# Pairwise top-k attention, then gated FFN, differential attention and gated FFN

A Trainium2 kernel in Tile, and a series of changes to it. Each change is traced through the code, then its result is given.

For each of four batches `phase_a` normalizes the input and projects it on TensorE; `pair_tile` then forms pairwise scores on VectorE, TensorE and ScalarE, and `topk_tile` picks 51 keys a row and gathers them by indirect DMA. `out_a` follows, then `ffn` and `attn_b` as generators, which `run` drives alone or interleaved, with their weights and most of their activations split into two float16 parts. SBUF holds `const` and `pairs` throughout, `init` until `ictx.close()`, and `ffn` after that; the PSUM tags `z`, `pz`, `sim` and `acc` take 3, 2, 1 and 2 of the eight banks. The tiles of a tag share its `bufs` slots, and the framework derives semaphore waits from the tiles that instructions read and write.

## The inputs

The reference program's inputs, by name, type and shape:

~~~text
L0_attn_a_x: float32 [4, 512, 512]
L0_attn_a_gamma: float32 [512]
L0_attn_a_beta: float32 [512]
L0_attn_a_W1: float32 [128, 512]
L0_attn_a_b1: float32 [128]
L0_attn_a_W2: float32 [64, 128]
L0_attn_a_b2: float32 [64]
L0_attn_a_W3: float32 [1, 64]
L0_attn_a_b3: float32 [1]
L0_attn_a_Wqkv: float32 [192, 512]
L0_attn_a_bqkv: float32 [192]
L0_attn_a_Wout: float32 [512, 64]
L0_attn_a_bout: float32 [512]
L0_attn_b_W_attn: float32 [512, 1536]
L0_attn_b_W_proj: float32 [512, 512]
L0_attn_b_lambda_q1: float32 [512]
L0_attn_b_lambda_k1: float32 [512]
L0_attn_b_lambda_q2: float32 [512]
L0_attn_b_lambda_k2: float32 [512]
L0_ffn_w_gate_up: float32 [4096, 512]
L0_ffn_w_down: float32 [512, 2048]
~~~

## The kernel

This version passes the check below.

~~~python
from contextlib import ExitStack
import numpy as np
import concourse.bass as bass
import concourse.tile as tile
from concourse import bass_isa, mybir
from concourse._compat import with_exitstack
from concourse.masks import make_identity
F32 = mybir.dt.float32
F16 = mybir.dt.float16
I32 = mybir.dt.int32
U32 = mybir.dt.uint32
AF = mybir.ActivationFunctionType
ALU = mybir.AluOpType
AX = mybir.AxisListType
PSUM = bass.MemoryType.PSUM
DRAM = bass.MemoryType.DRAM
RED = bass_isa.ReduceOp
B, S, D = 4, 512, 512
NT = S // 128
KK = D // 128
INTER = 2048
NC = INTER // 128
TOPK = 51
ROUNDS = (TOPK + 7) // 8
GROUPS = (13, 13, 13, 12)
EPS = 1e-5
SX = 2.0 ** 10
PK_G, PK_B, PK_B1, PK_B2, PK_W3, PK_B3, PK_M1, PK_M2, PK_N = 0, 4, 8, 9, 10, 11, 12, 13, 14
@with_exitstack
def hybrid_block(ctx: ExitStack, tc: tile.TileContext, I, out, stage=99):
    nc = tc.nc
    V, A, P, T, SP = nc.vector, nc.scalar, nc.gpsimd, nc.tensor, nc.sync
    ps = ctx.enter_context(tc.tile_pool(name="ps", bufs=3, space=PSUM))
    dram = ctx.enter_context(tc.tile_pool(name="dram", bufs=1, space=DRAM))
    cpool = ctx.enter_context(tc.tile_pool(name="const", bufs=1))
    pp = ctx.enter_context(tc.tile_pool(name="pairs", bufs=2))
    ictx = ctx.enter_context(ExitStack())
    ip = ictx.enter_context(tc.tile_pool(name="init", bufs=1))
    def const(name, shape, dt=F32, pool=None):
        return (pool or cpool).tile(shape, dt, name=name, tag=name)
    def zt(name):
        return ps.tile([128, 512], F32, name=name, tag="z", bufs=3)
    def pzt(name):
        return ps.tile([128, 512], F32, name=name, tag="pz", bufs=2)
    def simt(name):
        return ps.tile([128, 512], F32, name=name, tag="sim", bufs=1)
    def acct(name):
        return ps.tile([128, 512], F32, name=name, tag="acc", bufs=2)
    def ibig(name, shape=(128, NT, D)):
        return ip.tile(list(shape), F32, name=name, tag="ibig", bufs=5)
    def wtmp(name):
        return ip.tile([128, 512], F32, name=name, tag="wtmp", bufs=8)
    def mm(o, l, r, st, sp):
        T.matmul(o, l, r, start=st, stop=sp)
    ident = const("ident", [128, 128])
    make_identity(nc, ident)
    half = const("half", [128, 8])
    P.memset(half, 0.5)
    nhalf = const("nhalf", [128, 8])
    P.memset(nhalf, -0.5)
    ebase = const("ebase", [128, 2])
    P.memset(ebase, float(np.float32(np.e)))
    ones = const("ones", [128, 32])
    P.memset(ones, 1.0)
    pk = const("pk", [128, PK_N])
    SP.dma_start(pk, I["pk"])
    w1t = const("w1t", [128, KK, 128], pool=ip)
    SP.dma_start(w1t, I["w1t"])
    wqkv = const("wqkv", [128, KK, 192], pool=ip)
    SP.dma_start(wqkv, I["wqkv"])
    bqkv = const("bqkv", [128, 192], pool=ip)
    SP.dma_start(bqkv, I["bqkv"].to_broadcast([128, 192]))
    wout = const("wout", [65, D])
    SP.dma_start(wout, I["wout"])
    w2t = const("w2t", [128, 64])
    SP.dma_start(w2t, I["w2t"])
    xa_d = [dram.tile([128, NT, D], F32, name=f"xa{b}", tag=f"xa{b}") for b in range(B)]
    kv_d = [dram.tile([S, 128], F32, name=f"kv{b}", tag=f"kv{b}") for b in range(B)]
    wf_d = [dram.tile([128, 2, 1536], F16, name=f"wf{c}", tag=f"wf{c}") for c in range(NC)]
    wx_d = [dram.tile([128, 2, 2, 512], F16, name=f"wx{c}", tag=f"wx{c}") for c in range(8)]
    pw = const("pw", [128, 5])
    ipw = const("ipw", [128, 5])
    sc = const("sc", [128, 16])
    s_gu, s_d, s_a, s_p, s_w = (sc[:, i : i + 1] for i in range(5))
    c_tanh, c_down, c_exp, c_proj, c_kv, w_up, w_dn = (sc[:, i : i + 1] for i in range(5, 12))
    w2s = const("w2s", [128, 2, 64], F16)
    def pow2(dst, src, n):
        P.partition_all_reduce(dst, src, 128, RED.max)
        P.tensor_tensor(dst, dst, half[:, 0:n], ALU.pow)
        V.tensor_scalar(dst, dst, 1e-18, None, ALU.max)
        V.tensor_scalar(dst.bitcast(I32), dst.bitcast(I32), 0x7F800000, None, ALU.bitwise_and)
    ab1 = const("ab1", [128, 1], pool=ip)
    def prep_w2():
        b1 = pk[:, PK_B1 : PK_B1 + 1]
        V.scalar_tensor_tensor(ab1, b1, -1.0, b1, ALU.mult, ALU.max)
        j2 = ip.tile([128, 64], F32, name="j2", tag="j2", bufs=1)
        n1 = const("n1", [128, 1], pool=ip)
        A.activation(j2, w2t, AF.Square, accum_out=n1)
        pow2(pw[:, 4:5], n1, 1)
        V.reciprocal(ipw[:, 4:5], pw[:, 4:5])
        V.tensor_scalar(s_w, ipw[:, 4:5], 2.0 ** 12, None, ALU.mult)
        V.tensor_scalar(w_up, ipw[:, 4:5], 2.0 ** 26, None, ALU.mult)
        V.tensor_scalar(w_dn, pw[:, 4:5], 2.0 ** -26, None, ALU.mult)
        wn = ip.tile([128, 64], F32, name="w2n", tag="j2", bufs=1)
        V.tensor_scalar(wn, w2t, s_w, -1.0, ALU.mult, ALU.mult)
        V.tensor_copy(w2s[:, 0, :], wn)
        V.tensor_tensor(w2s[:, 1, :], wn, w2s[:, 0, :], ALU.subtract)
    def prep_scales():
        n2 = const("n2", [128, 68], pool=ip)
        loads = [I["wgu"][t * 128 : (t + 1) * 128] for t in range(32)]
        loads += [I["wdn"][t * 128 : (t + 1) * 128, q * 512 : (q + 1) * 512] for t in range(4) for q in range(4)]
        loads += [I["wat"][t * 128 : (t + 1) * 128] for t in range(12)]
        loads += [I["wpr"][t * 128 : (t + 1) * 128] for t in range(4)]
        for i, src in enumerate(loads):
            w = wtmp(f"wn{i}")
            SP.dma_start(w, src)
            A.activation(w, w, AF.Square, accum_out=n2[:, i : i + 1])
        V.tensor_reduce(n2[:, 64:68], n2[:, 32:48].rearrange("p (t q) -> p t q", q=4), AX.X, ALU.add)
        nm = const("nm4", [128, 4], pool=ip)
        for k, (lo, hi) in enumerate(((0, 32), (64, 68), (48, 60), (60, 64))):
            V.tensor_reduce(nm[:, k : k + 1], n2[:, lo:hi], AX.X, ALU.max)
        pow2(pw[:, 0:4], nm, 4)
        V.reciprocal(ipw[:, 0:4], pw[:, 0:4])
        for k, e in enumerate((9, 12, 9, 12)):
            V.tensor_scalar(sc[:, k : k + 1], ipw[:, k : k + 1], 2.0 ** e, None, ALU.mult)
        p = [pw[:, i : i + 1] for i in range(4)]
        V.tensor_scalar(c_tanh, p[0], 2.0 ** -20, None, ALU.mult)
        V.tensor_scalar(c_down, p[0], p[0], 2.0 ** -16, ALU.mult, ALU.mult)
        V.tensor_scalar(c_down, c_down, p[1], None, ALU.mult)
        V.tensor_scalar(c_proj, p[2], p[3], 2.0 ** -21, ALU.mult, ALU.mult)
        V.tensor_scalar(c_proj, c_proj, 0.8, None, ALU.mult)
    def prep_lambda():
        dt_ = ip.tile([128, 2], F32, name="ldot", tag="ldot", bufs=1)
        for i in range(2):
            lv = [wtmp(f"lam{i}_{j}") for j in range(2)]
            for j in range(2):
                k = 2 * j + i
                SP.dma_start(lv[j], I["lam"][:, k * D : (k + 1) * D].to_broadcast([128, D]))
            V.tensor_tensor(lv[0], lv[0], lv[1], ALU.mult)
            V.tensor_reduce(dt_[:, i : i + 1], lv[0], AX.X, ALU.add)
        ev = ip.tile([128, 2], F32, name="lexp", tag="lexp", bufs=1)
        P.tensor_tensor(ev, ebase, dt_, ALU.pow)
        lm = ip.tile([128, 4], F32, name="lmv", tag="lmv", bufs=1)
        lam, nlam, mx, ic = (lm[:, i : i + 1] for i in range(4))
        V.tensor_tensor(lam, ev[:, 0:1], ev[:, 1:2], ALU.subtract)
        V.tensor_scalar(lam, lam, 0.2, None, ALU.add)
        V.tensor_scalar(nlam, lam, -1.0, None, ALU.mult)
        V.tensor_tensor(mx, lam, nlam, ALU.max)
        V.tensor_scalar(mx, mx, 1.0, None, ALU.max)
        V.reciprocal(ic, mx)
        V.scalar_tensor_tensor(c_kv, pk[:, PK_M2 : PK_M2 + 1], nlam, pk[:, PK_M1 : PK_M1 + 1], ALU.mult, ALU.add)
        V.tensor_scalar(c_kv, c_kv, ic, 2.0 ** -15, ALU.mult, ALU.mult)
        V.tensor_scalar(c_exp, pw[:, 2:3], pw[:, 2:3], 2.0 ** -12, ALU.mult, ALU.mult)
        V.tensor_scalar(c_exp, c_exp, mx, None, ALU.mult)
    def prep_split():
        jobs = [(I["wf"][c, :, q * 512 : (q + 1) * 512], wf_d[c][:, :, q * 512 : (q + 1) * 512], s_d if q == 2 else s_gu)
                for c in range(NC) for q in range(3)]
        jobs += [(I["wx"][:, c, :], wx_d[c // 2][:, :, c % 2, :], s_a if c < 12 else s_p) for c in range(16)]
        for i, (src, dst, s) in enumerate(jobs):
            w = wtmp(f"wr{i}")
            SP.dma_start(w, src)
            o = ip.tile([128, 2, 512], F16, name=f"ws{i}", tag="ws", bufs=6)
            A.activation(o[:, 0, :], w, AF.Copy, scale=s)
            V.scalar_tensor_tensor(o[:, 1, :], w, s, o[:, 0, :], ALU.mult, ALU.subtract)
            SP.dma_start(dst, o)
    def layernorm(pool, name, src, dst, tiles, scale=1.0, on_act=False):
        n, t0 = len(tiles), tiles[0]
        st = pool.tile([128, n, 6], F32, name=name + "st", tag="lnst", bufs=2)
        mv = pool.tile([128, n, 2], F32, name=name + "mv", tag="lnmv", bufs=2)
        rs = pool.tile([128, 3, n], F32, name=name + "rs", tag="lnrs", bufs=2)
        for i, t in enumerate(tiles):
            V.bn_stats(st[:, i, :], src[:, t, :])
        for i in range(n):
            V.bn_aggr(mv[:, i, :], st[:, i, :])
        V.tensor_scalar(rs[:, 0, :], mv[:, :, 1], EPS, scale ** -2.0, ALU.add, ALU.mult)
        P.tensor_tensor(rs[:, 1, :], rs[:, 0, :], nhalf[:, 0:n], ALU.pow)
        if on_act:
            V.scalar_tensor_tensor(rs[:, 2, :], mv[:, :, 0], -1.0, rs[:, 1, :], ALU.mult, ALU.mult)
        for i, t in enumerate(tiles):
            if on_act:
                A.activation(dst[:, t, :], src[:, t, :], AF.Identity, scale=rs[:, 1, i : i + 1], bias=rs[:, 2, i : i + 1])
            else:
                V.tensor_scalar(dst[:, t, :], src[:, t, :], mv[:, i, 0:1], rs[:, 1, i : i + 1], ALU.subtract, ALU.mult)
    st_a = {}
    def phase_a(b):
        x = ibig(f"x{b}")
        SP.dma_start(x, I["x"][b].rearrange("(t p) d -> p t d", p=128))
        xl = ibig(f"xl{b}")
        layernorm(ip, f"ln0_{b}", x, xl, range(NT))
        V.tensor_tensor(x, x, xl, ALU.add)
        SP.dma_start(xa_d[b], x)
        layernorm(ip, f"ln1_{b}", xl, xl, range(NT), on_act=True)
        xn = ibig(f"xnT{b}", (128, KK, S))
        for k in range(KK):
            tp = zt(f"xt{b}_{k}")
            for t in range(NT):
                T.transpose(tp[:, t * 128 : (t + 1) * 128], xl[:, t, k * 128 : (k + 1) * 128], ident)
            A.activation(xn[:, k, :], tp, AF.Identity, scale=pk[:, PK_G + k : PK_G + k + 1], bias=pk[:, PK_B + k : PK_B + k + 1])
        hp = zt(f"hp{b}")
        for k in range(KK):
            mm(hp, w1t[:, k, :], xn[:, k, :], k == 0, k == KK - 1)
        m1 = ip.tile([128, 8], F32, name=f"hm{b}", tag="hm", bufs=2)
        V.tensor_reduce(m1[:, 0:1], hp, AX.X, ALU.max, apply_absolute_value=True)
        V.tensor_tensor(m1[:, 0:1], m1[:, 0:1], ab1, ALU.add)
        P.partition_all_reduce(m1[:, 1:2], m1[:, 0:1], 128, RED.max)
        V.tensor_scalar(m1[:, 1:2], m1[:, 1:2], 1e-18, None, ALU.max)
        V.tensor_scalar(m1[:, 1:2].bitcast(I32), m1[:, 1:2].bitcast(I32), 0x7F800000, None, ALU.bitwise_and)
        V.reciprocal(m1[:, 2:3], m1[:, 1:2])
        V.tensor_scalar(m1[:, 3:4], m1[:, 2:3], 2.0 ** 14, None, ALU.mult)
        V.tensor_scalar(m1[:, 4:5], m1[:, 2:3], w_up, pk[:, PK_B2 : PK_B2 + 1], ALU.mult, ALU.mult)
        V.tensor_scalar(m1[:, 5:6], m1[:, 1:2], w_dn, pk[:, PK_W3 : PK_W3 + 1], ALU.mult, ALU.mult)
        V.tensor_scalar(m1[:, 6:7], m1[:, 3:4], pk[:, PK_B1 : PK_B1 + 1], None, ALU.mult)
        ht = ibig(f"ht{b}", (128, 2, 2, S))
        hc, tr = ht[:, 0], ht[:, 1]
        A.activation(hc[:, 0, :], hp, AF.Copy, scale=m1[:, 3:4])
        A.activation(hc[:, 1, :], hp, AF.Identity, scale=m1[:, 3:4], bias=m1[:, 6:7])
        V.tensor_scalar(tr.bitcast(I32), hc.bitcast(I32), -8192, None, ALU.bitwise_and)
        hw = pp.tile([128, 2, S], F32, name=f"hw{b}", tag="hw", bufs=4)
        hv = hw.bitcast(F16).rearrange("p a (n t) -> p a n t", t=2)
        A.copy(hv[:, :, :, 1], tr)
        V.tensor_tensor(hv[:, :, :, 0], hc, tr, ALU.subtract)
        zp = zt(f"zp{b}")
        av = hw[:, 1, :].bitcast(F16).rearrange("p (g s k t) -> p g s k t", s=2, k=16, t=2)
        for n, (w, t) in enumerate(((0, 0), (1, 1), (0, 1))):
            for s in range(2):
                mm(zp[64 * s : 64 * s + 64, 0:256], w2s[:, w, :], av[:, :, s, :, t], n == 0, n == 2)
        zb = pp.tile([128, 256], F32, name=f"zb{b}", tag="zb", bufs=4)
        V.tensor_scalar(zb, zp[:, 0:256], -1.0, m1[:, 4:5], ALU.mult, ALU.add)
        w3 = pp.tile([128, 47], F32, name=f"w3{b}", tag="w3", bufs=4)
        P.memset(w3, 0.0)
        V.tensor_copy(w3[0:64, 15:16], m1[0:64, 5:6])
        V.tensor_copy(w3[64:128, 31:32], m1[64:128, 5:6])
        q = pp.tile([128, NT, 64], F32, name=f"q{b}", tag="q", bufs=4)
        kv = ip.tile([128, NT, 128], F32, name=f"kvs{b}", tag="kv", bufs=2)
        for t in range(NT):
            qp = zt(f"qp{b}_{t}")
            for k in range(KK):
                mm(qp[:, 0:192], xn[:, k, t * 128 : (t + 1) * 128], wqkv[:, k, :], k == 0, k == KK - 1)
            V.tensor_tensor(q[:, t, :], qp[:, 0:64], bqkv[:, 0:64], ALU.add)
            V.tensor_tensor(kv[:, t, :], qp[:, 64:192], bqkv[:, 64:192], ALU.add)
        SP.dma_start(kv_d[b].rearrange("(t p) e -> p t e", p=128), kv)
        st_a[b] = (hw, zb, w3, q)
    sims = {}
    def pair_tile(b, it):
        free = b == 0
        hw, zb, w3, _ = st_a[b]
        sim = simt(f"sim{b}_{it}")
        for k in range(16):
            rr = []
            for g in range(4):
                i1 = it * 128 + g * 32 + k
                m = pp.tile([128, 2, S], F32, name=f"m{b}_{i1}", tag="m", bufs=3)
                V.tensor_scalar(m[:, 0, :], hw[:, 0, :], hw[:, 1, i1 : i1 + 1], None, ALU.min)
                V.tensor_scalar(m[:, 1, :], hw[:, 0, :], hw[:, 1, i1 + 16 : i1 + 17], None, ALU.min)
                mv = m.bitcast(F16).rearrange("p a (n t) -> p a n t", t=2)
                z = zt(f"z{b}_{i1}") if free and g % 2 else pzt(f"z{b}_{i1}")
                for n, (w, t) in enumerate(((0, 0), (1, 1), (0, 1))):
                    for s in range(2):
                        mm(z[64 * s : 64 * s + 64, :], w2s[:, w, :], mv[:, s, :, t], n == 0, n == 2)
                r = pp.tile([128, S], F32, name=f"r{b}_{i1}", tag="r", bufs=5)
                c = it * 64 + g * 16 + k
                A.activation(r, z, AF.Relu, bias=zb[:, c : c + 1])
                rr.append(r)
            for g in range(4):
                mm(sim[32 * g : 32 * g + 32, :], w3[:, 15 - k : 47 - k], rr[g], k == 0, k == 15)
        s = pp.tile([128, S], F32, name=f"sims{b}_{it}", tag="sims", bufs=2)
        A.activation(s, sim, AF.Identity, bias=pk[:, PK_B3 : PK_B3 + 1])
        dg = s[:, it * 128 : (it + 1) * 128]
        P.affine_select(dg, dg, [[-1, 128]], ALU.not_equal, 0.0, base=0, channel_multiplier=1)
        sims[b, it] = s
    aos = {}
    def topk_tile(b, it):
        s = sims.pop((b, it))
        idx = pp.tile([128, 8 * ROUNDS], U32, name=f"idx{b}_{it}", tag="idx")
        vm = pp.tile([128, 8 * ROUNDS], F32, name=f"vm{b}_{it}", tag="vm")
        for r in range(ROUNDS):
            sl = slice(8 * r, 8 * r + 8)
            V.max(vm[:, sl], s)
            V.max_index(idx[:, sl], vm[:, sl], s)
            if r + 1 < ROUNDS:
                V.match_replace(s, vm[:, sl], s, -3.0e38)
        q = st_a[b][3][:, it, :]
        sc_ = pp.tile([128, TOPK, 32], F32, name=f"sc{b}_{it}", tag="sc", bufs=1)
        gs = []
        lo = 0
        for gi, n in enumerate(GROUPS):
            g = pp.tile([128, 13, 128], F32, name=f"g{b}_{it}_{gi}", tag="g", bufs=5)
            for j in range(n):
                P.indirect_dma_start(
                    g[:, j, :], None, kv_d[b], bass.IndirectOffsetOnAxis(ap=idx[:, lo + j : lo + j + 1], axis=0))
            V.tensor_tensor(g[:, :n, 0:64], g[:, :n, 0:64], q.unsqueeze(1).to_broadcast([128, n, 64]), ALU.mult)
            V.tensor_tensor(sc_[:, lo : lo + n, :], g[:, :n, 0:32], g[:, :n, 32:64], ALU.add)
            gs.append((g, lo, n))
            lo += n
        mx = pp.tile([128, 2, 32], F32, name=f"mx{b}_{it}", tag="mx")
        V.tensor_reduce(mx[:, 0, :], sc_.rearrange("p n h -> p h n"), AX.X, ALU.max)
        V.tensor_tensor(sc_, sc_, mx[:, 0, :].unsqueeze(1).to_broadcast([128, TOPK, 32]), ALU.subtract)
        A.activation(sc_, sc_, AF.Exp, scale=float(1.0 / np.sqrt(2.0)))
        V.tensor_reduce(mx[:, 1, :], sc_.rearrange("p n h -> p h n"), AX.X, ALU.add)
        V.reciprocal(mx[:, 1, :], mx[:, 1, :])
        pa = pp.tile([128, 4, 64], F32, name=f"pa{b}_{it}", tag="pa", bufs=1)
        for gi, (g, lo, n) in enumerate(gs):
            pv = g[:, :n, 64:128]
            V.tensor_tensor(
                pv.rearrange("p n (d h) -> p n d h", d=2),
                pv.rearrange("p n (d h) -> p n d h", d=2),
                sc_[:, lo : lo + n, :].unsqueeze(2).to_broadcast([128, n, 2, 32]), ALU.mult)
            V.tensor_reduce(pa[:, gi, :], pv.rearrange("p n c -> p c n"), AX.X, ALU.add)
        ao = pp.tile([128, 64], F32, name=f"ao{b}_{it}", tag="ao", bufs=8)
        V.tensor_reduce(ao, pa.rearrange("p g c -> p c g"), AX.X, ALU.add)
        V.tensor_tensor(
            ao.rearrange("p (d h) -> p d h", d=2), ao.rearrange("p (d h) -> p d h", d=2),
            mx[:, 1, :].unsqueeze(1).to_broadcast([128, 2, 32]), ALU.mult)
        aos[b, it] = ao
    def bigt(name, shape=(128, NT, D), dt=F32):
        return fp.tile(list(shape), dt, name=name, tag="big", bufs=5)
    def out_a(b):
        X = fp.tile([128, NT, D], F32, name=f"X{b}", tag="X", bufs=2)
        SP.dma_start(X, xa_d[b])
        for it in range(NT):
            tp = zt(f"aop{b}_{it}")
            T.transpose(tp[0:64, 0:128], aos.pop((b, it)), ident)
            at = fp.tile([65, 128], F32, name=f"at{b}_{it}", tag="at", bufs=2)
            P.memset(at[64:65, :], 1.0)
            A.copy(at[0:64, :], tp[0:64, 0:128])
            op = zt(f"op{b}_{it}")
            mm(op, at, wout, True, True)
            V.tensor_tensor(X[:, it, :], op, X[:, it, :], ALU.add)
        return X
    def normed_t(name, X):
        xh = bigt(name + "xh")
        xt = bigt(name + "xt", (128, 2, KK, S), F16)
        for hf in range(2):
            tiles = range(2 * hf, 2 * hf + 2)
            layernorm(fp, f"{name}{hf}", X, xh, tiles, scale=SX)
            for t in tiles:
                tp = zt(f"{name}t{t}")
                for k in range(KK):
                    T.transpose(tp[:, k * 128 : (k + 1) * 128], xh[:, t, k * 128 : (k + 1) * 128], ident)
                tv = tp.rearrange("p (k n) -> p k n", k=KK)
                cs = slice(t * 128, (t + 1) * 128)
                A.copy(xt[:, 0, :, cs], tv)
                V.tensor_tensor(xt[:, 1, :, cs], tv, xt[:, 0, :, cs], ALU.subtract)
        return xt
    PARTS = ((0, 0), (0, 1), (1, 0))
    def ffn(name, X):
        xt = normed_t(name, X)
        H = S // 2
        def down(acc, h, w, c):
            for n, (i, j) in enumerate(PARTS):
                for t in range(2):
                    mm(acc[t], h[:, i, t * 128 : (t + 1) * 128], w[:, j, :], c == 0 and n == 0, c == NC - 1 and n == 2)
        def load_wd(nm, c):
            w = fp.tile([128, 2, 512], F16, name=f"{name}{nm}{c}", tag="wd", bufs=3)
            SP.dma_start(w, wf_d[c][:, :, 1024:1536])
            return w
        def add(acc, t0):
            for t in range(2):
                V.scalar_tensor_tensor(X[:, t0 + t, :], acc[t], c_down, X[:, t0 + t, :], ALU.mult, ALU.add)
        hk = fp.tile([128, NC, 2, H], F16, name=f"{name}hk", tag="hk", bufs=1)
        acc = [acct(f"{name}a{t}") for t in range(2)]
        for c in range(NC):
            w = fp.tile([128, 2, 2, KK, 128], F16, name=f"{name}w{c}", tag="wgu", bufs=2)
            SP.dma_start(w.rearrange("p h g k m -> p h (g k m)"), wf_d[c][:, :, 0:1024])
            wd = load_wd("wd", c)
            gu = []
            for g in range(2):
                z = zt(f"{name}z{c}_{g}")
                n = 0
                for (i, j) in PARTS:
                    for k in range(KK):
                        mm(z, w[:, i, g, k, :], xt[:, j, k, :], n == 0, n == 11)
                        n += 1
                gu.append(z)
            t = fp.tile([128, S], F32, name=f"{name}t{c}", tag="ft", bufs=2)
            A.activation(t, gu[0], AF.Tanh, scale=c_tanh)
            V.scalar_tensor_tensor(t, t, 1.0, gu[0], ALU.add, ALU.mult)
            V.scalar_tensor_tensor(t, gu[1], 2.0 ** -35, t, ALU.mult, ALU.mult)
            ha = fp.tile([128, 2, H], F16, name=f"{name}h{c}", tag="fh", bufs=2)
            for h, ts_ in ((ha, slice(0, H)), (hk[:, c], slice(H, S))):
                A.copy(h[:, 0, :], t[:, ts_])
                V.tensor_tensor(h[:, 1, :], t[:, ts_], h[:, 0, :], ALU.subtract)
            down(acc, ha, wd, c)
            yield
        add(acc, 0)
        acc = [acct(f"{name}b{t}") for t in range(2)]
        for c in range(NC):
            down(acc, hk[:, c], load_wd("we", c), c)
            if c % 4 == 3:
                yield
        add(acc, 2)
    def attn_b(name, X, late=False):
        xt = normed_t(name, X)
        qk_d = []
        for g in range(4):
            w = fp.tile([128, 2, 2, KK, 128], F16, name=f"{name}wq{g}", tag="wgu", bufs=2)
            SP.dma_start(w.rearrange("p h j k m -> p h j (k m)"), wx_d[g])
            qk_d.append(dram.tile([2, 2, 128, S], F16, name=f"{name}qkd{g}", tag="qkd", bufs=8))
            for a in range(2):
                z = zt(f"{name}qk{g}_{a}")
                n = 0
                for (i, j) in PARTS:
                    for k in range(KK):
                        mm(z, w[:, i, a, k, :], xt[:, j, k, :], n == 0, n == 11)
                        n += 1
                hl = fp.tile([128, 2, S], F16, name=f"{name}hl{g}_{a}", tag="hl", bufs=2)
                cs = 2.0 ** -13 if a == 0 else c_kv
                A.activation(hl[:, 0, :], z, AF.Copy, scale=cs)
                V.scalar_tensor_tensor(hl[:, 1, :], z, cs, hl[:, 0, :], ALU.mult, ALU.subtract)
                SP.dma_start(qk_d[g][a].rearrange("h p n -> p h n"), hl)
            yield
        def load2(nm, c):
            w = bigt(name + nm, (128, 2, 2, 2, 512), F16)
            for kp in range(2):
                SP.dma_start(w[:, kp], wx_d[c + kp])
            return w
        def rows(z, l, w, t):
            n = 0
            for (i, j) in PARTS:
                for k in range(KK):
                    mm(z, l[:, i, k, t * 128 : (t + 1) * 128], w[:, k // 2, j, k % 2, :], n == 0, n == 11)
                    n += 1
        v = bigt(name + "v", (128, NT, D))
        ws = load2("wv", 4)
        for t in range(NT):
            z = zt(f"{name}v{t}")
            rows(z, xt, ws, t)
            A.copy(v[:, t, :], z)
            yield
        def stack(g):
            qks = bigt(f"{name}qks{g}", (98, 2, 4, S), F16)
            qs, ks = qks[:, 0], qks[:, 1]
            for dst, a, order in ((qs, 0, (0, 0, 1)), (ks, 1, (0, 1, 0))):
                for r, part in enumerate(order):
                    SP.dma_start(dst[32 * r : 32 * r + 32], qk_d[g][a, part].rearrange("(h r) n -> r h n", h=4))
            P.memset(ks[96:98], 2.0 ** 11)
            nm = fp.tile([128, 4, 4], F32, name=f"{name}nm{g}", tag="nm", bufs=2)
            for h in range(4):
                for t in range(NT):
                    z = zt(f"{name}s{g}_{h}_{t}")
                    mm(z, qs[0:96, h, t * 128 : (t + 1) * 128], ks[0:96, h, :], True, True)
                    V.tensor_reduce(nm[:, h, t : t + 1], z, AX.X, ALU.max)
                yield
            ms = fp.tile([128, 32], F32, name=f"{name}ms{g}", tag="ms", bufs=2)
            mh = fp.tile([128, 16], F16, name=f"{name}mh{g}", tag="mh", bufs=2)
            nf = nm.rearrange("p h t -> p (h t)")
            V.tensor_scalar(nf, nf, -(2.0 ** -11), None, ALU.mult)
            V.tensor_copy(mh, nf)
            V.tensor_copy(ms[:, 0:16], mh)
            V.tensor_tensor(ms[:, 16:32], nf, mh, ALU.subtract)
            zm = zt(f"{name}mt{g}")
            T.transpose(zm[0:32, 0:128], ms, ident)
            mr = fp.tile([32, 128], F16, name=f"{name}mr{g}", tag="mr", bufs=2)
            A.copy(mr, zm[0:32, 0:128])
            for part in range(2):
                SP.dma_start(qs[96 + part : 97 + part].rearrange("o h (t n) -> o (h t) n", n=128), mr[16 * part : 16 * part + 16, :])
            stacks.append((qs, ks))
        stacks = []
        yield from stack(0)
        at = bigt(name + "ao", (128, 2, KK, S), F16)
        for g in range(4):
            if g < 3:
                yield from stack(g + 1)
            qs, ks = stacks[g]
            if late:
                av, al = simt(f"{name}av{g}"), pzt(f"{name}al{g}")
            else:
                av, al = acct(f"{name}av{g}"), acct(f"{name}al{g}")
            for st in range(NT):
                pt = [fp.tile([128, S], F32, name=f"{name}pt{g}_{st}_{h}", tag="pt", bufs=6) for h in range(4)]
                for h in range(4):
                    z = zt(f"{name}st{g}_{st}_{h}")
                    mm(z, ks[:, h, st * 128 : (st + 1) * 128], qs[:, h, :], True, True)
                    A.activation(pt[h], z, AF.Exp, scale=c_exp)
                for h in range(4):
                    c0 = (4 * g + h) * 32
                    mm(av[32 * h : 32 * h + 32, :], v[:, st, c0 : c0 + 32], pt[h], st == 0, st == NT - 1)
                for h in range(4):
                    mm(al[32 * h : 32 * h + 32, :], ones, pt[h], st == 0, st == NT - 1)
                yield
            rl = fp.tile([128, S], F32, name=f"{name}rl{g}", tag="ft", bufs=2)
            V.reciprocal(rl, al)
            V.scalar_tensor_tensor(rl, av, 2.0 ** -10, rl, ALU.mult, ALU.mult)
            A.copy(at[:, 0, g, :], rl)
            V.tensor_tensor(at[:, 1, g, :], rl, at[:, 0, g, :], ALU.subtract)
            yield
        ws = load2("wp", 6)
        for t in range(NT):
            z = zt(f"{name}p{t}")
            rows(z, at, ws, t)
            V.scalar_tensor_tensor(X[:, t, :], z, c_proj, X[:, t, :], ALU.mult, ALU.add)
            yield
    def run(*gens):
        for g in gens:
            if len(gens) == 1:
                for _ in g[0]:
                    pass
        if len(gens) > 1:
            done = [0] * len(gens)
            live = set(range(len(gens)))
            while live:
                i = min(live, key=lambda j: done[j] / gens[j][1])
                if next(gens[i][0], True) is not None:
                    live.discard(i)
                done[i] += 1
    def store(b, X):
        SP.dma_start(out[b].rearrange("(t p) d -> p t d", p=128), X)
    prep_w2()
    phase_a(0)
    phase_a(1)
    prep_scales()
    for it in range(NT):
        pair_tile(0, it)
        if it:
            topk_tile(0, it - 1)
        if it == 2:
            prep_lambda()
    topk_tile(0, NT - 1)
    prep_split()
    phase_a(2)
    phase_a(3)
    ictx.close()
    fp = ctx.enter_context(tc.tile_pool(name="ffn", bufs=2))
    X = {}
    for b in range(1, B):
        for it in range(NT):
            pair_tile(b, it)
            if it:
                topk_tile(b, it - 1)
        topk_tile(b, NT - 1)
        f = b - 1
        X[f] = out_a(f)
        run((ffn(f"f{f}", X[f]), 1))
        if f < B - 2:
            run((attn_b(f"b{f}", X[f]), 1))
            run((ffn(f"e{f}", X[f]), 1))
            store(f, X[f])
    X[3] = out_a(3)
    run((attn_b("b2", X[2], True), 45), (ffn("f3", X[3]), 20))
    run((ffn("e2", X[2]), 20), (attn_b("b3", X[3], True), 45))
    store(2, X[2])
    run((ffn("e3", X[3]), 1))
    store(3, X[3])
def _layouts(v):
    f = {k[3:]: np.ascontiguousarray(np.asarray(a)) for k, a in v.items()}
    perm = np.array([2 * h + d for d in range(2) for h in range(32)])
    wqkv = f["attn_a_Wqkv"].reshape(3, 64, D)[:, perm].reshape(192, D)
    bqkv = f["attn_a_bqkv"].reshape(3, 64)[:, perm].reshape(1, 192)
    kt = lambda w: w.T.reshape(KK, 128, -1).transpose(1, 0, 2)
    m1 = np.tile(np.repeat(np.array([1.0, 0.0], np.float32), 16), 4)[:, None]
    pk = np.concatenate(
        [f["attn_a_gamma"].reshape(KK, 128).T, f["attn_a_beta"].reshape(KK, 128).T, f["attn_a_b1"][:, None],
         np.tile(f["attn_a_b2"], 2)[:, None], np.tile(f["attn_a_W3"][0], 2)[:, None],
         np.broadcast_to(f["attn_a_b3"], (128, 1)), m1, 1.0 - m1], axis=1)
    wgu, wdn = f["ffn_w_gate_up"], f["ffn_w_down"]
    g = wgu.reshape(2, NC, 128, KK, 128).transpose(1, 4, 0, 3, 2).reshape(NC, 128, 1024)
    d = wdn.T.reshape(NC, 128, D)
    wat, wpr = f["attn_b_W_attn"], f["attn_b_W_proj"]
    c = np.arange(256).reshape(4, 4, 16)
    cols = []
    for t in range(4):
        for o in (0, 256):
            cols.append(np.concatenate([np.concatenate([c[t, h] + o, c[t, h] + o + 512]) for h in range(4)]))
    wx = [wat[:, i].reshape(KK, 128, 128).transpose(1, 0, 2).reshape(128, 512) for i in cols]
    wx += [wat[k * 128 : (k + 1) * 128, 1024:] for k in range(KK)]
    wx += [wpr[k * 128 : (k + 1) * 128] for k in range(KK)]
    lam = np.concatenate([f["attn_b_lambda_" + n] for n in ("q1", "q2", "k1", "k2")])[None]
    r = {
        "x": f["attn_a_x"], "pk": pk, "w1t": kt(f["attn_a_W1"]), "wqkv": kt(wqkv), "bqkv": bqkv,
        "wout": np.concatenate([f["attn_a_Wout"][:, perm].T, f["attn_a_bout"][None]]), "w2t": f["attn_a_W2"].T,
        "wgu": wgu, "wdn": wdn, "wat": wat.T, "wpr": wpr, "wf": np.concatenate([g, d], axis=2),
        "wx": np.stack(wx, axis=1), "lam": lam,
    }
    return {k: np.ascontiguousarray(a) for k, a in r.items()}
def kernel(**inputs):
    import concourse.bacc as bacc
    from concourse.bass_utils import run_bass_kernel_spmd
    arrays = _layouts(inputs)
    nc = bacc.Bacc("TRN2", target_bir_lowering=False, num_devices=1)
    I = {k: nc.dram_tensor(k, a.shape, mybir.dt.from_np(a.dtype), kind="ExternalInput").ap() for k, a in arrays.items()}
    out = nc.dram_tensor("out", (B, S, D), F32, kind="ExternalOutput").ap()
    with tile.TileContext(nc, schedule_with_timeline_sim=True) as tc:
        hybrid_block(tc, I, out)
    r = run_bass_kernel_spmd(nc, [arrays], core_ids=[0])
    return r.results[0]["out"]
~~~

## The check

Each version is built for the chip and then run in the instruction-level simulator with its race detector on. The run must end, and the outputs must be finite and agree with the reference within bounds. A version can fail by a data race (a PSUM bank conflict among them), a semaphore race, a deadlock, NaN or inf, wrong values, a read of memory that it has not written, or a refusal by the build. The simulator fills memory that was never written with NaN and refuses most reads of bytes that still belong to an earlier tile. Tile gives a tile its slot at its first write; tiles of one tag take their slots in the order in which the code first writes them, while other ready work may be reordered; a deadlock over slots is found when the kernel is built.

## Change 1, to the kernel above

~~~diff
--- before.py
+++ after.py
@@ -89,10 +89,7 @@
         P.tensor_tensor(dst, dst, half[:, 0:n], ALU.pow)
         V.tensor_scalar(dst, dst, 1e-18, None, ALU.max)
         V.tensor_scalar(dst.bitcast(I32), dst.bitcast(I32), 0x7F800000, None, ALU.bitwise_and)
-    ab1 = const("ab1", [128, 1], pool=ip)
     def prep_w2():
-        b1 = pk[:, PK_B1 : PK_B1 + 1]
-        V.scalar_tensor_tensor(ab1, b1, -1.0, b1, ALU.mult, ALU.max)
         j2 = ip.tile([128, 64], F32, name="j2", tag="j2", bufs=1)
         n1 = const("n1", [128, 1], pool=ip)
         A.activation(j2, w2t, AF.Square, accum_out=n1)
@@ -201,7 +198,7 @@
             mm(hp, w1t[:, k, :], xn[:, k, :], k == 0, k == KK - 1)
         m1 = ip.tile([128, 8], F32, name=f"hm{b}", tag="hm", bufs=2)
         V.tensor_reduce(m1[:, 0:1], hp, AX.X, ALU.max, apply_absolute_value=True)
-        V.tensor_tensor(m1[:, 0:1], m1[:, 0:1], ab1, ALU.add)
+        V.scalar_tensor_tensor(m1[:, 0:1], pk[:, PK_B1 : PK_B1 + 1], 0.0, m1[:, 0:1], ALU.abs_max, ALU.add)
         P.partition_all_reduce(m1[:, 1:2], m1[:, 0:1], 128, RED.max)
         V.tensor_scalar(m1[:, 1:2], m1[:, 1:2], 1e-18, None, ALU.max)
         V.tensor_scalar(m1[:, 1:2].bitcast(I32), m1[:, 1:2].bitcast(I32), 0x7F800000, None, ALU.bitwise_and)
@@ -257,7 +254,7 @@
                 for n, (w, t) in enumerate(((0, 0), (1, 1), (0, 1))):
                     for s in range(2):
                         mm(z[64 * s : 64 * s + 64, :], w2s[:, w, :], mv[:, s, :, t], n == 0, n == 2)
-                r = pp.tile([128, S], F32, name=f"r{b}_{i1}", tag="r", bufs=5)
+                r = pp.tile([128, S], F32, name=f"r{b}_{i1}", tag="r", bufs=6)
                 c = it * 64 + g * 16 + k
                 A.activation(r, z, AF.Relu, bias=zb[:, c : c + 1])
                 rr.append(r)
~~~

The change drops the `ab1` tile, takes the absolute value of the `PK_B1` column inside a `V.scalar_tensor_tensor` with `ALU.abs_max` in `phase_a`, and raises tag `r` to `bufs=6`. Two things are to be checked: whether the new instruction leaves |b1| plus the row maximum in `m1[:, 0:1]`, and whether the pools open together, `ffn` included, still fit in an SBUF partition.

`V.scalar_tensor_tensor(m1[:, 0:1], pk[:, PK_B1 : PK_B1 + 1], 0.0, m1[:, 0:1], ALU.abs_max, ALU.add)` is meant to take the larger magnitude of b1 and 0.0, which is |b1|, and to add the row maximum that `V.tensor_reduce` left in `m1[:, 0:1]`. The output is the same column as the second input, element for element. No reader of `ab1` remains.

A slot of tag `r` is [128, 512] float32, 2,048 B per partition. With slots rounded up to 32 B, `const` takes 3,488 B. `pairs` takes 96,256 B with five `r` slots and 98,304 B with six. `ffn` takes 112,832 B: 40,960 for `big`, 16,384 each for `X` and `hk`, 12,288 for `pt` and 26,816 for the rest.

`ictx.close()` has released `init`, where `ab1` stood, before `ffn` opens, so dropping `ab1` frees nothing there. The three open pools need 214,624 B. The Trainium skill's page "SBUF — State Buffer" leaves 224 KiB less a 16 KiB reserve, 212,992 B. Pool `ffn` cannot be placed.

Verdict: the build refuses it.

Result: the version was refused by the build.

~~~text
ValueError: Not enough space for pool "ffn" with 110.1875 kb per partition, max_allocated=0 in MemoryType.SB. There was 108.4375 kb per partition left
  Pool allocated at kernel.py:520
  line 580, in kernel: hybrid_block(tc, I, out)
~~~

## Change 2, to the kernel above

~~~diff
--- before.py
+++ after.py
@@ -212,6 +212,9 @@
         V.tensor_scalar(m1[:, 6:7], m1[:, 3:4], pk[:, PK_B1 : PK_B1 + 1], None, ALU.mult)
         ht = ibig(f"ht{b}", (128, 2, 2, S))
         hc, tr = ht[:, 0], ht[:, 1]
+        h32 = None
+        if b == 0:
+            h32 = hc = ip.tile([128, 2, S], F32, name="h32", tag="h32")
         A.activation(hc[:, 0, :], hp, AF.Copy, scale=m1[:, 3:4])
         A.activation(hc[:, 1, :], hp, AF.Identity, scale=m1[:, 3:4], bias=m1[:, 6:7])
         V.tensor_scalar(tr.bitcast(I32), hc.bitcast(I32), -8192, None, ALU.bitwise_and)
~~~

For batch 0 the change points `hc` in `phase_a` at a new tile `h32` in the `init` pool, leaving `tr` in `ht`. Two things are to be checked: whether every read of `hc` and `tr` for each batch finds bytes written in the buffer it now names, and whether the `init` pool with `h32` fits in SBUF beside `const` and `pairs`.

For batch 0, `hc` is the whole of `h32`, [128, 2, 512] float32, the shape of `ht[:, 0]`. The two `A.activation` lines write `hc[:, 0, :]` and `hc[:, 1, :]`. Its readers, the `ALU.bitwise_and` line and `V.tensor_tensor(hv[:, :, :, 0], hc, tr, ALU.subtract)`, come later and wait on that tile. `tr` is still `ht[:, 1]`, written whole by the `ALU.bitwise_and` line before `A.copy(hv[:, :, :, 1], tr)`. Batch 0's `ht[:, 0]` is never written and never read; in other batches both names lie in `ht` and are written by the same lines. `ht` takes its `ibig` slot at the `tr` write, still fourth after `x`, `xl` and `xn`, with five slots.

`h32` is made once and needs one slot of 4,096 B. `init` grows from 80,800 B to 84,896 B per partition; with 3,488 B of `const` and 96,256 B of `pairs` that is 184,640 B of about 208 KiB. `ictx.close()` releases `h32` before `ffn` opens, whose 112,832 B bring the pools then open to 212,576 B.

Verdict: it passes the check.

Result: the version passed the check.

## Change 3, on top of change 2

~~~diff
--- before.py
+++ after.py
@@ -24,6 +24,7 @@
 ROUNDS = (TOPK + 7) // 8
 GROUPS = (13, 13, 13, 12)
 EPS = 1e-5
+ACT_ROWS = (1,)
 SX = 2.0 ** 10
 PK_G, PK_B, PK_B1, PK_B2, PK_W3, PK_B3, PK_M1, PK_M2, PK_N = 0, 4, 8, 9, 10, 11, 12, 13, 14
 @with_exitstack
@@ -84,6 +85,7 @@
     s_gu, s_d, s_a, s_p, s_w = (sc[:, i : i + 1] for i in range(5))
     c_tanh, c_down, c_exp, c_proj, c_kv, w_up, w_dn = (sc[:, i : i + 1] for i in range(5, 12))
     w2s = const("w2s", [128, 2, 64], F16)
+    w2f = const("w2f", [128, 64], pool=ip)
     def pow2(dst, src, n):
         P.partition_all_reduce(dst, src, 128, RED.max)
         P.tensor_tensor(dst, dst, half[:, 0:n], ALU.pow)
@@ -105,6 +107,7 @@
         V.tensor_scalar(wn, w2t, s_w, -1.0, ALU.mult, ALU.mult)
         V.tensor_copy(w2s[:, 0, :], wn)
         V.tensor_tensor(w2s[:, 1, :], wn, w2s[:, 0, :], ALU.subtract)
+        V.tensor_scalar(w2f, w2t, s_w, None, ALU.mult)
     def prep_scales():
         n2 = const("n2", [128, 68], pool=ip)
         loads = [I["wgu"][t * 128 : (t + 1) * 128] for t in range(32)]
@@ -242,27 +245,36 @@
             V.tensor_tensor(q[:, t, :], qp[:, 0:64], bqkv[:, 0:64], ALU.add)
             V.tensor_tensor(kv[:, t, :], qp[:, 64:192], bqkv[:, 64:192], ALU.add)
         SP.dma_start(kv_d[b].rearrange("(t p) e -> p t e", p=128), kv)
-        st_a[b] = (hw, zb, w3, q)
+        st_a[b] = (hw, zb, w3, q, h32, m1)
     sims = {}
     def pair_tile(b, it):
         free = b == 0
-        hw, zb, w3, _ = st_a[b]
+        by_act = ACT_ROWS if b == 0 else ()
+        hw, zb, w3, _, h32, m1 = st_a[b]
         sim = simt(f"sim{b}_{it}")
         for k in range(16):
             rr = []
             for g in range(4):
                 i1 = it * 128 + g * 32 + k
                 m = pp.tile([128, 2, S], F32, name=f"m{b}_{i1}", tag="m", bufs=3)
-                V.tensor_scalar(m[:, 0, :], hw[:, 0, :], hw[:, 1, i1 : i1 + 1], None, ALU.min)
-                V.tensor_scalar(m[:, 1, :], hw[:, 0, :], hw[:, 1, i1 + 16 : i1 + 17], None, ALU.min)
-                mv = m.bitcast(F16).rearrange("p a (n t) -> p a n t", t=2)
                 z = zt(f"z{b}_{i1}") if free and g % 2 else pzt(f"z{b}_{i1}")
-                for n, (w, t) in enumerate(((0, 0), (1, 1), (0, 1))):
+                r = pp.tile([128, S], F32, name=f"r{b}_{i1}", tag="r", bufs=5)
+                if g in by_act:
                     for s in range(2):
-                        mm(z[64 * s : 64 * s + 64, :], w2s[:, w, :], mv[:, s, :, t], n == 0, n == 2)
-                r = pp.tile([128, S], F32, name=f"r{b}_{i1}", tag="r", bufs=5)
-                c = it * 64 + g * 16 + k
-                A.activation(r, z, AF.Relu, bias=zb[:, c : c + 1])
+                        i = i1 + 16 * s
+                        A.activation(m[:, s, :], h32[:, 0, :], AF.Relu, scale=-1.0, bias=h32[:, 1, i : i + 1])
+                        mm(z[64 * s : 64 * s + 64, :], w2f, m[:, s, :], True, True)
+                    bias = m1[:, 4:5]
+                else:
+                    V.tensor_scalar(m[:, 0, :], hw[:, 0, :], hw[:, 1, i1 : i1 + 1], None, ALU.min)
+                    V.tensor_scalar(m[:, 1, :], hw[:, 0, :], hw[:, 1, i1 + 16 : i1 + 17], None, ALU.min)
+                    mv = m.bitcast(F16).rearrange("p a (n t) -> p a n t", t=2)
+                    for n, (w, t) in enumerate(((0, 0), (1, 1), (0, 1))):
+                        for s in range(2):
+                            mm(z[64 * s : 64 * s + 64, :], w2s[:, w, :], mv[:, s, :, t], n == 0, n == 2)
+                    c = it * 64 + g * 16 + k
+                    bias = zb[:, c : c + 1]
+                A.activation(r, z, AF.Relu, bias=bias)
                 rr.append(r)
             for g in range(4):
                 mm(sim[32 * g : 32 * g + 32, :], w3[:, 15 - k : 47 - k], rr[g], k == 0, k == 15)
~~~

The change has batch 0's group 1 in `pair_tile` form its differences on ScalarE from `h32` and multiply them in float32 by `w2f`, which `prep_w2` fills. Two things are to be checked: whether `w2f`, with its sign and scale, and bias `m1[:, 4:5]` give the `r` of the other path, and whether `h32` and `m1` keep their slots until `pair_tile` has read them.

Let x be `h32[:, 1, i : i + 1]` and y be `h32[:, 0, :]`. The other path multiplies min(y, x) by `w2s`, the float16 parts of -`s_w`·W2, and adds `zb`, which is `s_w`·W2·x + `m1[:, 4:5]`. As x - min(y, x) = relu(x - y), it yields `s_w`·W2·relu(x - y) + `m1[:, 4:5]`. The new activation computes func(scale·in + bias), as the Trainium skill's page "ScalarE: Activation LUTs" states, hence relu(x - y); `w2f` is +`s_w`·W2, written in `prep_w2` after `s_w`. Row `i1 + 16 * s` goes to partitions from `64 * s` on both paths. The Trainium skill's page "PSUM — Partial Sum Buffer" confines the clearing by a starting matmul to the quadrants it writes, so the halves are independent.

`h32` is made once, for batch 0, in a one-slot tag. `hm` has two slots, and its third tile is first written in `phase_a(2)`, after every `pair_tile(0, it)`; a tile that takes batch 0's slot waits for their reads. `init`, which holds `h32`, `m1` and `w2f`, closes after `phase_a(3)`. For later batches `by_act` is empty, so `h32` as `None` goes unread. `st_a[b][3]` is still `q`.

Verdict: it passes the check.

Result: the version passed the check.

## Change 4, to the kernel above

~~~diff
--- before.py
+++ after.py
@@ -89,10 +89,7 @@
         P.tensor_tensor(dst, dst, half[:, 0:n], ALU.pow)
         V.tensor_scalar(dst, dst, 1e-18, None, ALU.max)
         V.tensor_scalar(dst.bitcast(I32), dst.bitcast(I32), 0x7F800000, None, ALU.bitwise_and)
-    ab1 = const("ab1", [128, 1], pool=ip)
     def prep_w2():
-        b1 = pk[:, PK_B1 : PK_B1 + 1]
-        V.scalar_tensor_tensor(ab1, b1, -1.0, b1, ALU.mult, ALU.max)
         j2 = ip.tile([128, 64], F32, name="j2", tag="j2", bufs=1)
         n1 = const("n1", [128, 1], pool=ip)
         A.activation(j2, w2t, AF.Square, accum_out=n1)
@@ -201,7 +198,7 @@
             mm(hp, w1t[:, k, :], xn[:, k, :], k == 0, k == KK - 1)
         m1 = ip.tile([128, 8], F32, name=f"hm{b}", tag="hm", bufs=2)
         V.tensor_reduce(m1[:, 0:1], hp, AX.X, ALU.max, apply_absolute_value=True)
-        V.tensor_tensor(m1[:, 0:1], m1[:, 0:1], ab1, ALU.add)
+        V.scalar_tensor_tensor(m1[:, 0:1], pk[:, PK_B1 : PK_B1 + 1], 0.0, m1[:, 0:1], ALU.abs_max, ALU.add)
         P.partition_all_reduce(m1[:, 1:2], m1[:, 0:1], 128, RED.max)
         V.tensor_scalar(m1[:, 1:2], m1[:, 1:2], 1e-18, None, ALU.max)
         V.tensor_scalar(m1[:, 1:2].bitcast(I32), m1[:, 1:2].bitcast(I32), 0x7F800000, None, ALU.bitwise_and)
@@ -376,7 +373,7 @@
             A.activation(t, gu[0], AF.Tanh, scale=c_tanh)
             V.scalar_tensor_tensor(t, t, 1.0, gu[0], ALU.add, ALU.mult)
             V.scalar_tensor_tensor(t, gu[1], 2.0 ** -35, t, ALU.mult, ALU.mult)
-            ha = fp.tile([128, 2, H], F16, name=f"{name}h{c}", tag="fh", bufs=2)
+            ha = fp.tile([128, 2, H], F16, name=f"{name}h{c}", tag="fh", bufs=3)
             for h, ts_ in ((ha, slice(0, H)), (hk[:, c], slice(H, S))):
                 A.copy(h[:, 0, :], t[:, ts_])
                 V.tensor_tensor(h[:, 1, :], t[:, ts_], h[:, 0, :], ALU.subtract)
~~~

The change drops the `ab1` tile, takes the absolute value of the `PK_B1` column inside a `V.scalar_tensor_tensor` with `ALU.abs_max` in `phase_a`, and raises tag `fh` to `bufs=3`. Two things are to be checked: whether the `ffn` pool still fits in an SBUF partition beside `const` and `pairs`, and whether the new instruction leaves |b1| plus the row maximum in `m1[:, 0:1]`.

`ha` is [128, 2, 256] float16, 1,024 B per partition in each slot of tag `fh`. With slots rounded up to 32 B, `ffn` takes 40,960 B for `big`, 16,384 each for `X` and `hk`, 12,288 for `pt`, 8,192 for `wgu`, 6,144 for `wd`, 4,096 each for `ft` and `hl`, 2,240 for the small tags and, with three slots, 3,072 for `fh`. That is 113,856 B.

`const` takes 3,488 B and `pairs` 96,256 B, and both are still open when `fp` is made. The three pools need 213,600 B. A partition of 224 KiB less the 16 KiB descriptor reserve offers about 212,800 B, so `ffn` cannot be placed. `ab1` stood in `init`, which `ictx.close()` has already released, so its 32 B do not count here.

In `phase_a`, `ALU.abs_max` of the `PK_B1` column with 0.0 is meant to give |b1|, and `ALU.add` to add the row maximum in `m1[:, 0:1]`. The build stops at the pool.

Verdict: the build refuses it.

Result: the version was refused by the build.

~~~text
ValueError: Not enough space for pool "ffn" with 111.1875 kb per partition, max_allocated=0 in MemoryType.SB. There was 110.4375 kb per partition left
  Pool allocated at kernel.py:520
  line 580, in kernel: hybrid_block(tc, I, out)
~~~

## Change 5, to the kernel above

~~~diff
--- before.py
+++ after.py
@@ -201,7 +201,7 @@
             mm(hp, w1t[:, k, :], xn[:, k, :], k == 0, k == KK - 1)
         m1 = ip.tile([128, 8], F32, name=f"hm{b}", tag="hm", bufs=2)
         V.tensor_reduce(m1[:, 0:1], hp, AX.X, ALU.max, apply_absolute_value=True)
-        V.tensor_tensor(m1[:, 0:1], m1[:, 0:1], ab1, ALU.add)
+        V.scalar_tensor_tensor(m1[:, 0:1], pk[:, PK_B1 : PK_B1 + 1], 0.0, m1[:, 0:1], ALU.abs_max, ALU.add)
         P.partition_all_reduce(m1[:, 1:2], m1[:, 0:1], 128, RED.max)
         V.tensor_scalar(m1[:, 1:2], m1[:, 1:2], 1e-18, None, ALU.max)
         V.tensor_scalar(m1[:, 1:2].bitcast(I32), m1[:, 1:2].bitcast(I32), 0x7F800000, None, ALU.bitwise_and)
@@ -257,7 +257,7 @@
                 for n, (w, t) in enumerate(((0, 0), (1, 1), (0, 1))):
                     for s in range(2):
                         mm(z[64 * s : 64 * s + 64, :], w2s[:, w, :], mv[:, s, :, t], n == 0, n == 2)
-                r = pp.tile([128, S], F32, name=f"r{b}_{i1}", tag="r", bufs=5)
+                r = pp.tile([128, S], F32, name=f"r{b}_{i1}", tag="r", bufs=6)
                 c = it * 64 + g * 16 + k
                 A.activation(r, z, AF.Relu, bias=zb[:, c : c + 1])
                 rr.append(r)
~~~

The change replaces the addition of `ab1` in `phase_a` by a `V.scalar_tensor_tensor` with `ALU.abs_max` on the `PK_B1` column, keeps the write of `ab1`, and raises tag `r` to `bufs=6`. Two things are to be checked: whether `const`, `pairs` and each pool open beside them fit in an SBUF partition, and whether `m1[:, 0:1]` still receives |b1| plus the row maximum.

Tag `r` holds [128, 512] float32 tiles, 2,048 B per partition each, so six slots take 12,288 B. `pairs` also holds 33,280 B for `g`, 16,384 for `hw`, 12,288 for `m`, 6,528 for `sc`, 4,096 each for `zb`, `q` and `sims`, and 5,248 for the small tags, 98,304 B in all. `const` adds 3,488 B.

While `init` is open it takes 80,800 B, and the sum of 182,592 B fits in about 208 KiB, which is 224 KiB less the 16 KiB descriptor reserve. `ictx.close()` then releases `init`, `ab1` included, and `ffn` opens. Its tags come to 112,832 B, of which `big` is 40,960, `X` and `hk` 16,384 each and `pt` 12,288. `const`, `pairs` and `ffn` together need 214,624 B, so `ffn` has no room.

The new instruction is meant to take `ALU.abs_max` of b1 and 0.0, which is |b1|, and to add the row maximum already in `m1[:, 0:1]`. `ab1` is still written and merely has no reader. The pool is refused.

Verdict: the build refuses it.

Result: the version was refused by the build.

~~~text
ValueError: Not enough space for pool "ffn" with 110.1875 kb per partition, max_allocated=0 in MemoryType.SB. There was 108.4375 kb per partition left
  Pool allocated at kernel.py:523
  line 583, in kernel: hybrid_block(tc, I, out)
~~~
